# A change to a kernel

A Trainium2 kernel in Tile for eight cores. Each change is traced through the code before it is run; then its result is given, and at the end why.

## The inputs

From the reference program:

~~~python
kernel_name = 'mk_adj_resnorm_d1_adj_r2_dffa20'
_drawn_inputs = setup_float32
def setup_float32(seed: int=0):
    np.random.seed(seed)
    _w = jnp.asarray
    def _rec_inputs():
        import jax
        import jax.numpy as jnp
        _gk = jax.random.key(0)
        x = -0.0002928 + 1 * jax.random.normal(jax.random.fold_in(_gk, 1), (8192, 128), jnp.float32)
        _w = (1.0 + jnp.arange(8192, dtype=jnp.float32)) ** (-0.5)
        _w = _w / _w.mean()
        _pij = jnp.clip(0.000976562 * _w[:, None] * _w[None, :], 0.0, 1.0)
        _a = jax.random.uniform(jax.random.fold_in(_gk, 2), (8192, 8192)) < _pij
        _a = jnp.logical_or(_a, jnp.eye(8192, dtype=bool))
        _af = _a.astype(jnp.float32)
        _af = _af * jax.random.uniform(jax.random.fold_in(_gk, 3), (8192, 8192), jnp.float32, 0.05, 6.10351e-05)
        adj = _af
        return (x, adj)
    x, adj = _rec_inputs()
    def _L0_gnn_setup():
        import jax, jax.numpy as jnp
        import numpy as np
        N_NODES = 8192
        D_FEAT = 128
        key = jax.random.key(0)
        k1, k2, k3, k4 = jax.random.split(key, 4)
        X = jax.random.normal(k1, (N_NODES, D_FEAT), dtype=jnp.float32)
        A_hat = jax.random.uniform(k2, (N_NODES, N_NODES), dtype=jnp.float32) / N_NODES
        w = jax.random.uniform(k3, (N_NODES,), dtype=jnp.float32)
        W_agg = jax.random.normal(k4, (D_FEAT, D_FEAT), dtype=jnp.float32) / np.sqrt(D_FEAT)
        return {'X': X, 'A_hat': A_hat, 'w': w, 'W_agg': W_agg}
    _L0_gnn_all = _L0_gnn_setup()
    _L0_gnn_in = {k: v for k, v in _L0_gnn_all.items() if k in ('w', 'W_agg')}
    del _L0_gnn_all
    return {'x': x, 'adj': adj, 'L0_gnn_w': _L0_gnn_in['w'], 'L0_gnn_W_agg': _L0_gnn_in['W_agg']}
def setup_float32(seed=0):
    import zlib
    import numpy as np
    out = dict(_drawn_inputs(seed))
    spreads = {}
    factors = {}
    for name, (base, spread) in spreads.items():
        noise = np.random.default_rng([zlib.crc32(name.encode()), seed]).standard_normal(out[name].shape)
        drawn = base * np.exp(spread * noise) if base else spread * noise
        out[name] = jnp.asarray(drawn.astype(out[name].dtype))
    for name, factor in factors.items():
        out[name] = (out[name] * factor).astype(out[name].dtype)
    return out
def setup_inputs():
    return {k: jnp.asarray(v).astype(jnp.bfloat16) for k, v in setup_float32(0).items()}
~~~

## The kernel

This version passes the check below.

~~~python
import concourse.bass as bass
import concourse.tile as tile
from concourse import mybir
from concourse.libnrt import (
    PhysicalAddress,
    get_dma_mask_from_physical,
    logical_to_physical_core_id,
)
FP32 = mybir.dt.float32
BF16 = mybir.dt.bfloat16
ALU = mybir.AluOpType
ACTF = mybir.ActivationFunctionType
ENG = mybir.EngineType
N_CORES = 8
N = 8192
D = 128
HALF = N // 2
PAIR_ROWS = 2048
EPS = 1e-5
class Chunk:
    def __init__(self, name, off, units, k):
        self.name, self.off, self.units, self.k = name, off, units, k
        self.n = sum(units)
        self.own, self.p = self.n // 2, self.n // 2 // k
class Direct:
    def __init__(self, name, off, units):
        self.name, self.off, self.units = name, off, units
        self.n = sum(units)
        self.k = self.n // 32
BIG = [Chunk(f"a{i}", 512 * i, (128,) * 4, 2) for i in range(3)]
SMALL = [Chunk("b", 1536, (128, 64, 64), 1), Chunk("c", 1792, (64, 64, 32), 1)]
SHARED = BIG + SMALL
DIRECT = [Direct("d0", 1952, (64,)), Direct("d1", 2016, (32,))]
D_OFF = DIRECT[0].off
D_ROWS = PAIR_ROWS - D_OFF
def input_shard_spec():
    return {"adj": (("core_a", "core_b"), "hbm")}
def route(arm, rank):
    lead = arm.logical - arm.logical % N_CORES
    target = logical_to_physical_core_id(lead + rank, arm.node_id_4, trn_type="TRN2")
    mask = get_dma_mask_from_physical(arm.pa.phys, target)
    return PhysicalAddress.from_phys(target), mask
def arrivals(arm, ranks):
    lead = arm.logical - arm.logical % N_CORES
    total = 0
    for r in ranks:
        src = logical_to_physical_core_id(lead + r, arm.node_id_4, trn_type="TRN2")
        total += get_dma_mask_from_physical(src, arm.pa.phys).bit_count()
    return total
def kernel(tc: tile.TileContext, ins: dict, outs: list) -> None:
    nc = tc.nc
    with (
        tc.sbuf_pool(name="const", bufs=1) as cpool,
        tc.sbuf_pool(name="araw", bufs=20) as apool,
        tc.sbuf_pool(name="work", bufs=3) as work,
        tc.sbuf_pool(name="tp", bufs=3) as tpool,
        tc.psum_pool(name="pagg", bufs=3) as pagg,
        tc.psum_pool(name="pout", bufs=2) as pout,
        tc.psum_pool(name="psig", bufs=1) as psig,
    ):
        part = {
            c.name: cpool.tile([128, c.own], BF16, name=f"part_{c.name}") for c in SHARED
        }
        recv = {
            c.name: cpool.tile([c.p, N_CORES, c.k, D], BF16, name=f"recv_{c.name}") for c in SHARED
        }
        for d in DIRECT:
            recv[d.name] = cpool.tile([128, 2, 4, d.n], BF16, name=f"recv_{d.name}")
            nc.vector.memset(recv[d.name][:], 0.0)
        shared = [t[:] for t in part.values()] + [t[:] for t in recv.values()]
        with (
            tc.collective(
                replica_groups=[list(range(N_CORES))],
                shared_outs=shared,
                sems=2 * len(SHARED) + len(DIRECT),
            ) as cc,
            tc.manual_schedule(
                engines={ENG.DVE, ENG.PE, ENG.Activation, ENG.SP, ENG.Pool}
            ),
        ):
            Body(tc, cc, ins, outs[0], part, recv, cpool, apool, work, tpool, pagg, pout, psig).run()
class Body:
    def __init__(self, tc, cc, ins, out, part, recv, cpool, apool, work, tpool, pagg, pout, psig):
        self.tc, self.nc, self.cc = tc, tc.nc, cc
        self.ins, self.out, self.part, self.recv = ins, out, part, recv
        self.cpool, self.apool, self.work, self.tpool = cpool, apool, work, tpool
        self.pagg, self.pout, self.psig = pagg, pout, psig
        names = [c.name for c in SHARED]
        self.xsem = {n: cc.sems[i] for i, n in enumerate(names)}
        gathered = names + [d.name for d in DIRECT]
        self.gsem = {n: cc.sems[len(names) + i] for i, n in enumerate(gathered)}
        self.hooks = []
        self.y, self.mv, self.rs, self.st, self.po_d = {}, {}, {}, {}, {}
    def setup(self):
        nc, cpool = self.nc, self.cpool
        x, w, wagg = self.ins["x"], self.ins["L0_gnn_w"], self.ins["L0_gnn_W_agg"]
        pid = nc.partition_id()
        h = pid & 1
        pair = nc.s_assert_within(pid >> 1, 0, 3)
        self.h, self.is0 = h, pid == 0
        self.x_sb = [cpool.tile([128, 16, D], BF16, name=f"x_sb{m}") for m in range(2)]
        x_half = x[bass.ds(h * HALF, HALF), :].rearrange("(q m r u) f -> m q r (u f)", q=4, m=2, r=32)
        for m in range(2):
            nc.scalar.dma_start(self.x_sb[m][:], x_half[m])
        w_row = cpool.tile([1, D_ROWS], BF16, name="w_row")
        nc.gpsimd.dma_start(
            w_row[:], w[bass.ds(pair * PAIR_ROWS + D_OFF, D_ROWS)].unsqueeze(0)
        )
        x2row = x[:, :].rearrange("(q k) f -> q (k f)", k=2)
        w2row = w[:].rearrange("(q k) -> q k", k=2)
        base2 = pair * (PAIR_ROWS // 2) + h
        base1 = pair * PAIR_ROWS + h
        nb, na = len(BIG), 128 * len(BIG)
        wo_a = cpool.tile([128, nb, 2], BF16, name="wo_a")
        xo_a = cpool.tile([128, nb, 2 * D], BF16, name="xo_a")
        wo, xo = {}, {}
        for i, c in enumerate(BIG):
            wo[c.name] = wo_a[:, i]
            xo[c.name] = xo_a[:, i].rearrange("p (k f) -> p k f", k=2)
        w_sb = self.w_sb = cpool.tile([D, D], BF16, name="w_sb")
        with nc.allow_non_contiguous_dma(reason="per-row scalars"):
            nc.gpsimd.dma_start(
                wo_a[:], w2row[bass.ds(base2, na, step=2)].rearrange("(s p) k -> p s k", s=nb)
            )
            for c in SMALL:
                t = wo[c.name] = cpool.tile([c.p, 1], BF16, name=f"wo_{c.name}")
                nc.gpsimd.dma_start(t[:], w[bass.ds(base1 + c.off, c.p, step=2)].unsqueeze(1))
            for d in DIRECT:
                t = wo[d.name] = cpool.tile([128, d.k], BF16, name=f"wo_{d.name}")
                nc.gpsimd.dma_start(
                    t[:], bass.AP(tensor=w, offset=d.off, ap=[[PAIR_ROWS, 4], [d.k, 32], [1, d.k]])
                )
        nc.gpsimd.dma_start(w_sb[:], wagg[:, :])
        nc.gpsimd.dma_start(
            xo_a[:], x2row[bass.ds(base2, na, step=2)].rearrange("(s p) c -> p s c", s=nb)
        )
        b, c = SMALL
        for ch in SMALL:
            xo[ch.name] = cpool.tile([ch.p, 1, D], BF16, name=f"xo_{ch.name}")
        nc.gpsimd.dma_start(xo[b.name][:, 0], x[bass.ds(base1 + b.off, b.p, step=2), :])
        self.late = [(xo[c.name][:, 0], x[bass.ds(base1 + c.off, c.p, step=2), :])]
        for d in DIRECT:
            t = xo[d.name] = cpool.tile([128, d.k, D], BF16, name=f"xo_{d.name}")
            rows = [[PAIR_ROWS * D, 4], [d.k * D, 32], [1, d.k * D]]
            self.late.append((t[:], bass.AP(tensor=x, offset=d.off * D, ap=rows)))
        eps_sb = self.eps_sb = cpool.tile([128, 1], FP32, name="eps_sb")
        nc.gpsimd.memset(eps_sb[:], EPS)
        ones = cpool.tile([1, 128], BF16, name="ones")
        nc.gpsimd.memset(ones[:], 1.0)
        self.sg, sn = {}, {}
        sg_a = cpool.tile([128, nb, 2], FP32, name="sg_a")
        sn_a = cpool.tile([128, nb, 2], FP32, name="sn_a")
        nc.scalar.activation(sg_a[:], wo_a[:], ACTF.Sigmoid)
        nc.scalar.activation(sn_a[:], wo_a[:], ACTF.Sigmoid, scale=-1.0)
        for i, c in enumerate(BIG):
            self.sg[c.name], sn[c.name] = sg_a[:, i], sn_a[:, i]
        for c in SMALL:
            t = self.sg[c.name] = cpool.tile([c.p, 1], FP32, name=f"sg_{c.name}")
            nc.scalar.activation(t[:], wo[c.name][:], ACTF.Sigmoid)
        for c in SMALL + DIRECT:
            p = c.p if c in SMALL else 128
            t = sn[c.name] = cpool.tile([p, c.k], FP32, name=f"sn_{c.name}")
            nc.scalar.activation(t[:], wo[c.name][:], ACTF.Sigmoid, scale=-1.0)
        pw = self.psig.tile([128, D_ROWS], FP32, name="pw")
        nc.tensor.matmul(pw[:], lhsT=ones[:], rhs=w_row[:], start=True, stop=True)
        self.s_bc = cpool.tile([128, D_ROWS], FP32, name="s_bc")
        nc.scalar.activation(self.s_bc[:], pw[:], ACTF.Sigmoid)
        warm = cpool.tile([128, 1], FP32, name="warm")
        nc.scalar.activation(warm[:], eps_sb[:], ACTF.Sqrt)
        self.x2, self.yo = {}, {}
        self.xo, self.sn = xo, sn
        for c in SHARED + DIRECT:
            p = 128 if c in DIRECT else c.p
            nc.gpsimd.tensor_scalar(sn[c.name][:], sn[c.name][:], 1.0, None, ALU.add)
            self.x2[c.name] = cpool.tile([p, c.k, D], FP32, name=f"x2_{c.name}")
            if c in DIRECT:
                self.yo[c.name] = cpool.tile([128, c.k, D], BF16, name=f"yo_{c.name}")
            else:
                self.yo[c.name] = self.recv[c.name][:, 0]
        for c in BIG + SMALL[:1]:
            for j in range(c.k):
                nc.gpsimd.tensor_scalar(
                    self.x2[c.name][:, j], xo[c.name][:, j], sn[c.name][:, j : j + 1], None, ALU.mult
                )
    def keep_late(self, c):
        for j in range(c.k):
            self.nc.scalar.activation(
                self.x2[c.name][:, j], self.xo[c.name][:, j], ACTF.Identity,
                scale=self.sn[c.name][:, j : j + 1],
            )
    def swap(self, c, agp):
        for arm in self.tc.SwitchCoreId([ENG.Pool], n=512):
            rank = arm.logical % N_CORES
            pa, mask = route(arm, rank ^ 1)
            self.cc.remote_dma(
                self.part[c.name][:], agp[:, 1 - rank % 2],
                remote_sem=self.xsem[c.name],
                pid=pa.pnc, routing_id=pa.rid, dma_engine_mask=mask,
            )
            self.cc.wait_inc(
                self.xsem[c.name], arrivals(arm, [rank ^ 1]), acquire=[self.part[c.name][:]]
            )
    def gather(self, *chunks):
        for arm in self.tc.SwitchCoreId([ENG.Pool], n=512):
            rank = arm.logical % N_CORES
            for c in chunks:
                dst, sem = self.recv[c.name], self.gsem[c.name]
                if rank == 0:
                    self.cc.wait_inc(sem, arrivals(arm, range(1, N_CORES)), acquire=[dst[:]])
                    continue
                pa, mask = route(arm, 0)
                if c in DIRECT:
                    slot, src = dst[:, rank % 2, rank // 2], dst[:, 0, 0]
                else:
                    slot, src = dst[:, rank], dst[:, 0]
                self.cc.remote_dma(
                    slot, src, remote_sem=sem,
                    pid=pa.pnc, routing_id=pa.rid, dma_engine_mask=mask,
                )
    def load(self, src, cols):
        raw = self.apool.tile([128, cols], BF16, name="raw", tag=f"raw{cols}",
                              bufs=6)
        self.nc.sync.dma_start(raw[:], src)
        return raw
    def group_src(self, row):
        return self.ins["adj"][row : row + 32, :].rearrange("c (q m) -> q c m", q=4)
    def transpose(self, dst, raw, ms):
        pairs = raw[:].bitcast(FP32).rearrange("p (m r b) -> p m b r", m=ms, r=32)
        flat = dst.rearrange("p t c e -> p (t c e)").bitcast(FP32)
        self.nc.vector.transpose(flat.rearrange("p (m b c) -> p m b c", m=ms, b=8), pairs)
    def unit(self, ps, off, n, pieces=1):
        nc, g = self.nc, n // 32
        nt, cols = 32 // pieces, 1024 // pieces
        for m in range(pieces):
            t_sb = self.tpool.tile([128, g, nt // 2, 32, 2], BF16, name="t_sb",
                                   tag=f"t{g}_{pieces}", bufs=5 if g == 4 else 3)
            for i in range(g):
                if self.early:
                    raw = self.early.pop(0)
                else:
                    src = self.group_src(off + 32 * i)
                    raw = self.load(src[:, :, m * cols : (m + 1) * cols], cols)
                self.transpose(t_sb[:, i], raw, 2 // pieces)
                self.groups += 1.0 / pieces
                self.run_hooks()
            for tt in range(nt):
                t = m * nt + tt
                nc.tensor.matmul(
                    ps, lhsT=self.x_sb[t // 16][:, t % 16],
                    rhs=t_sb[:, :, tt // 2, :, tt % 2],
                    start=(t == 0), stop=(t == 31),
                )
    def run_hooks(self):
        while self.hooks and self.hooks[0][0] <= self.groups:
            self.hooks.pop(0)[1]()
    def at(self, lag, fn):
        self.hooks.append((self.groups + lag, fn))
        self.hooks.sort(key=lambda e: e[0])
    def project(self, c, agp):
        nc, p = self.nc, c.p
        po = self.pout.tile([128, 2, D], FP32, name="po")
        for j in range(c.k):
            mine = agp[:, bass.ds(self.h, 1), :].rearrange("f o (p k) -> f (o k) p", k=c.k)[:, j]
            nc.tensor.matmul(po[:p, j], lhsT=mine, rhs=self.w_sb[:], start=True, stop=False)
            other = self.part[c.name][:].rearrange("f (p k) -> f k p", k=c.k)[:, j]
            nc.tensor.matmul(po[:p, j], lhsT=other, rhs=self.w_sb[:], start=False, stop=True)
        z = self.work.tile([128, 2, D], FP32, name="z")
        for j in range(c.k):
            nc.scalar.activation(
                z[:p, j], po[:p, j], ACTF.Relu, scale=self.sg[c.name][:, j : j + 1]
            )
        self.y[c.name] = z
    def bn(self, name, p, j):
        if j == 0:
            self.st[name] = self.work.tile([128, 2, 6], FP32, name=f"st_{name}", bufs=1)
        self.nc.vector.bn_stats(self.st[name][:p, j], self.y[name][:p, j])
    def aggregate(self, name, p, k):
        nc = self.nc
        mv = self.mv[name] = self.work.tile([128, 2, 2], FP32, name=f"mv_{name}", bufs=1)
        rs = self.rs[name] = self.work.tile([128, 2], FP32, name=f"rs_{name}", bufs=1)
        for j in range(k):
            nc.vector.bn_aggr(mv[:p, j], self.st[name][:p, j])
        nc.scalar.activation(rs[:p, :k], mv[:p, :k, 1], ACTF.Sqrt, bias=self.eps_sb[:p])
    def add(self, c):
        z = self.y[c.name]
        self.nc.vector.tensor_tensor(
            z[: c.p, : c.k], z[: c.p, : c.k], self.x2[c.name][:], ALU.add
        )
        self.bn(c.name, c.p, 0)
    def add_rest(self, c):
        for j in range(1, c.k):
            self.bn(c.name, c.p, j)
        self.aggregate(c.name, c.p, c.k)
    def invert(self, name, p, k):
        self.nc.vector.reciprocal(self.rs[name][:p, :k], self.rs[name][:p, :k])
    def normalise(self, c):
        nc, name, k = self.nc, c.name, c.k
        p = 128 if c in DIRECT else c.p
        mv, rs, y = self.mv[name], self.rs[name], self.y[name]
        nb = self.work.tile([128, 2], FP32, name=f"nb_{name}", bufs=1)
        self.invert(name, p, k)
        nc.vector.scalar_tensor_tensor(
            nb[:p, :k], mv[:p, :k, 0], -1.0, rs[:p, :k], ALU.mult, ALU.mult
        )
        for j in range(k):
            nc.scalar.activation(
                self.yo[name][:, j], y[:p, j], ACTF.Identity,
                bias=nb[:p, j : j + 1], scale=rs[:p, j : j + 1],
            )
    def send_out(self, c):
        self.normalise(c)
        self.gather(c)
    def shared_chunk(self, c, lags=(), last=None):
        agp = self.work.tile([128, 2, c.own], BF16, name="agp", tag=f"agp{c.n}", bufs=2)
        done = 0
        for n in c.units:
            ps = self.pagg.tile([128, 128], FP32, name="ps")
            self.unit(ps[:, :n], c.off + done, n)
            half = slice(done // 2, (done + n) // 2)
            evac = self.nc.scalar.copy(
                agp[:, :, half].rearrange("f h (p k) -> f p h k", k=c.k),
                ps[:, :n].rearrange("f (p h k) -> f p h k", h=2, k=c.k),
            )
            done += n
        self.swap(c, agp)
        steps = (
            lambda: self.project(c, agp), lambda: self.add(c), lambda: self.add_rest(c), last
        )
        for lag, fn in zip(lags, steps):
            self.at(lag, lambda fn=fn: fn(c) if fn is last else fn())
        return agp, evac
    def direct_chunk(self, d, pieces):
        ps = self.pagg.tile([128, 128], FP32, name="ps")
        done = 0
        for n in d.units:
            self.unit(ps[:, done : done + n], d.off + done, n, pieces)
            done += n
        return ps
    def direct_evac(self, d, ps):
        ag = self.recv[d.name][:, 0, 0]
        o = d.off - D_OFF
        self.nc.vector.tensor_tensor(ag, ps[:, : d.n], self.s_bc[:, o : o + d.n], ALU.mult)
    def direct_project(self, d):
        nc = self.nc
        po = self.pout.tile([128, d.k, D], FP32, name=f"po_{d.name}", bufs=1)
        for b in range(d.k):
            for hh in range(2):
                lhsT = self.recv[d.name][:, hh].rearrange("f q (i k) -> f k (q i)", k=d.k)[:, b]
                nc.tensor.matmul(
                    po[:, b], lhsT=lhsT, rhs=self.w_sb[:],
                    start=(hh == 0), stop=(hh == 1),
                )
        self.po_d[d.name] = po
    def direct_add(self, d):
        y = self.y[d.name] = self.work.tile([128, d.k, D], FP32, name=f"y_{d.name}", bufs=1)
        self.nc.vector.scalar_tensor_tensor(
            y[:], self.po_d[d.name][:], 0.0, self.x2[d.name][:], ALU.max, ALU.add
        )
    def direct_stats(self, d):
        for j in range(d.k):
            self.bn(d.name, 128, j)
        self.aggregate(d.name, 128, d.k)
    def direct_last(self, d):
        nc = self.nc
        mv, rs, y = self.mv[d.name], self.rs[d.name], self.y[d.name]
        self.invert(d.name, 128, d.k)
        for j in range(d.k):
            nc.vector.tensor_scalar(
                self.yo[d.name][:, j], y[:, j], mv[:, j, 0:1], rs[:, j : j + 1],
                ALU.subtract, ALU.mult,
            )
    def store_shared(self, c, queue):
        w = 2 * c.k * D
        dst = bass.AP(
            tensor=self.out, offset=c.off * D, ap=[[w, c.p], [PAIR_ROWS * D, 4], [1, w]]
        )
        src = self.recv[c.name][:].rearrange("p (q h) k f -> p q (h k f)", h=2)
        return queue.dma_start(dst, src, cond=self.is0)
    def store_direct(self, d):
        dst = bass.AP(
            tensor=self.out, offset=d.off * D,
            ap=[[PAIR_ROWS * D, 4], [d.k * D, 32], [1, d.k * D]],
        )
        self.nc.sync.dma_start(
            dst, self.yo[d.name][:].rearrange("p k f -> p (k f)"), cond=self.is0
        )
    def run(self):
        self.groups = 0.0
        self.early = [self.load(self.group_src(32 * i), 1024) for i in range(4)]
        self.setup()
        a0, a1, a2 = BIG
        b, c = SMALL
        d0, d1 = DIRECT
        self.shared_chunk(a0, (10, 12, 13, 14), self.send_out)
        self.shared_chunk(a1, (10, 12, 13, 14), self.send_out)
        self.shared_chunk(a2, (7, 10, 11, 12), self.send_out)
        agp_b, _ = self.shared_chunk(b)
        self.at(6.4, lambda: self.project(b, agp_b))
        agp_c, evac_c = self.shared_chunk(c)
        ps0 = self.direct_chunk(d0, 2)
        ps1 = self.direct_chunk(d1, 2)
        for dst, src in self.late:
            self.nc.sync.dma_start(dst, src)
        for ch in (c, d0, d1):
            self.keep_late(ch)
        self.add(b)
        self.add_rest(b)
        self.direct_evac(d0, ps0)
        self.normalise(b)
        self.direct_evac(d1, ps1)
        self.project(c, agp_c)
        self.gather(d0, d1)
        self.direct_project(d0)
        self.direct_project(d1)
        self.add(c)
        self.add_rest(c)
        self.direct_add(d0)
        self.normalise(c)
        self.gather(b, c)
        self.direct_stats(d0)
        self.direct_add(d1)
        self.direct_stats(d1)
        self.direct_last(d1)
        self.normalise(d0)
        self.store_shared(a0, self.nc.sync)
        second = self.store_shared(a1, self.nc.sync)
        self.tc.add_manual_dep(
            second.ins, evac_c.ins.name,
            mybir.DependencyInfo(mybir.DependencyClass.Sync, mybir.DependencyReason.DATA),
            reason="stores after the last swap",
        )
        for ch in (a2, b):
            self.store_shared(ch, self.nc.sync)
        self.store_shared(c, self.nc.scalar)
        self.store_direct(d1)
        self.store_direct(d0)
~~~

## The check

Each version is built for the chip and then run in the instruction-level simulator with its race detector on. The run must end, and the outputs must be finite and agree with the reference within bounds. A version can fail by a data race, a semaphore race, a deadlock, NaN or inf, wrong values, a read of memory that it has not written, or a refusal by the build. The simulator fills memory that was never written with NaN and refuses most reads of bytes that still belong to an earlier tile. Tile gives a tile its slot at its first write; tiles of one tag take their slots in the order in which the code first writes them, while other ready work may be reordered; a deadlock over slots is found when the kernel is built. The race detector takes semaphore waits and drains, with what follows from them, as order. Queue order serves between TensorE's matmuls and transposes, except in the row-tile case below; on another engine it does not order a compute instruction's write after an earlier compute instruction's read, whatever the distance. It also counts as data races, when nothing orders them, two engines on one PSUM bank and 32-partition quadrant, reads included; two matmuls from different row tiles of one tiling mode into one bank and quadrant; and two Pool instructions in which different Q7 cores both read or both write the same 16 partitions, the cores being counted from each operand's start partition. A wait on an engine's compute instruction covers its earlier compute instructions. Most reads of SBUF or PSUM bytes last written under another tensor's name are refused, padding included.

## Change 1, to the kernel above

~~~diff
--- before.py
+++ after.py
@@ -169,6 +169,11 @@
         nc.scalar.activation(warm[:], eps_sb[:], ACTF.Sqrt)
         self.x2, self.yo = {}, {}
         self.xo, self.sn = xo, sn
+        self.zsum, self.xsum, self.squares, self.nm = {}, {}, {}, {}
+        for c in BIG:
+            for kind, store in (("zs", self.zsum), ("xs", self.xsum), ("sq", self.squares)):
+                t = store[c.name] = cpool.tile([128, 2], FP32, name=f"{kind}_{c.name}")
+                nc.gpsimd.memset(t[:], 0.0)
         for c in SHARED + DIRECT:
             p = 128 if c in DIRECT else c.p
             nc.gpsimd.tensor_scalar(sn[c.name][:], sn[c.name][:], 1.0, None, ALU.add)
@@ -178,15 +183,13 @@
             else:
                 self.yo[c.name] = self.recv[c.name][:, 0]
         for c in BIG + SMALL[:1]:
-            for j in range(c.k):
-                nc.gpsimd.tensor_scalar(
-                    self.x2[c.name][:, j], xo[c.name][:, j], sn[c.name][:, j : j + 1], None, ALU.mult
-                )
-    def keep_late(self, c):
+            self.keep(c)
+    def keep(self, c):
         for j in range(c.k):
             self.nc.scalar.activation(
                 self.x2[c.name][:, j], self.xo[c.name][:, j], ACTF.Identity,
                 scale=self.sn[c.name][:, j : j + 1],
+                accum_out=self.xsum[c.name][:, j : j + 1] if c in BIG else None,
             )
     def swap(self, c, agp):
         for arm in self.tc.SwitchCoreId([ENG.Pool], n=512):
@@ -267,7 +270,8 @@
         z = self.work.tile([128, 2, D], FP32, name="z")
         for j in range(c.k):
             nc.scalar.activation(
-                z[:p, j], po[:p, j], ACTF.Relu, scale=self.sg[c.name][:, j : j + 1]
+                z[:p, j], po[:p, j], ACTF.Relu, scale=self.sg[c.name][:, j : j + 1],
+                accum_out=self.zsum[c.name][:, j : j + 1] if c in BIG else None,
             )
         self.y[c.name] = z
     def bn(self, name, p, j):
@@ -281,6 +285,31 @@
         for j in range(k):
             nc.vector.bn_aggr(mv[:p, j], self.st[name][:p, j])
         nc.scalar.activation(rs[:p, :k], mv[:p, :k, 1], ACTF.Sqrt, bias=self.eps_sb[:p])
+    def big_add(self, c):
+        nc, k = self.nc, c.k
+        z = self.y[c.name]
+        nc.gpsimd.tensor_tensor(z[:], z[:], self.x2[c.name][:], ALU.add)
+        nm = self.nm[c.name] = self.work.tile([128, 2], FP32, name="nm")
+        nc.gpsimd.tensor_tensor(nm[:], self.zsum[c.name][:], self.xsum[c.name][:], ALU.add)
+        nc.gpsimd.tensor_scalar(nm[:], nm[:], -1.0 / D, None, ALU.mult)
+    def big_var(self, c):
+        nc, k = self.nc, c.k
+        junk = self.work.tile([128, 2, D], BF16, name="junk")
+        ss = self.squares[c.name]
+        for j in range(k):
+            nc.scalar.activation(
+                junk[:, j], self.y[c.name][:, j], ACTF.Square,
+                bias=self.nm[c.name][:, j : j + 1], accum_out=ss[:, j : j + 1],
+            )
+        nc.scalar.activation(ss[:], ss[:], ACTF.Sqrt, bias=self.eps_sb[:], scale=1.0 / D)
+    def big_out(self, c):
+        nc = self.nc
+        for j in range(c.k):
+            nc.gpsimd.tensor_scalar(
+                self.yo[c.name][:, j], self.y[c.name][:, j], self.nm[c.name][:, j : j + 1],
+                self.squares[c.name][:, j : j + 1], ALU.add, ALU.divide,
+            )
+        self.gather(c)
     def add(self, c):
         z = self.y[c.name]
         self.nc.vector.tensor_tensor(
@@ -310,7 +339,7 @@
     def send_out(self, c):
         self.normalise(c)
         self.gather(c)
-    def shared_chunk(self, c, lags=(), last=None):
+    def shared_chunk(self, c, lags=()):
         agp = self.work.tile([128, 2, c.own], BF16, name="agp", tag=f"agp{c.n}", bufs=2)
         done = 0
         for n in c.units:
@@ -324,10 +353,11 @@
             done += n
         self.swap(c, agp)
         steps = (
-            lambda: self.project(c, agp), lambda: self.add(c), lambda: self.add_rest(c), last
+            lambda: self.project(c, agp), lambda: self.big_add(c),
+            lambda: self.big_var(c), lambda: self.big_out(c),
         )
         for lag, fn in zip(lags, steps):
-            self.at(lag, lambda fn=fn: fn(c) if fn is last else fn())
+            self.at(lag, fn)
         return agp, evac
     def direct_chunk(self, d, pieces):
         ps = self.pagg.tile([128, 128], FP32, name="ps")
@@ -369,12 +399,13 @@
                 self.yo[d.name][:, j], y[:, j], mv[:, j, 0:1], rs[:, j : j + 1],
                 ALU.subtract, ALU.mult,
             )
-    def store_shared(self, c, queue):
-        w = 2 * c.k * D
+    def store_shared(self, c, queue, lo=0, hi=None):
+        w, hi = 2 * c.k * D, hi or c.p
         dst = bass.AP(
-            tensor=self.out, offset=c.off * D, ap=[[w, c.p], [PAIR_ROWS * D, 4], [1, w]]
-        )
-        src = self.recv[c.name][:].rearrange("p (q h) k f -> p q (h k f)", h=2)
+            tensor=self.out, offset=c.off * D + lo * w,
+            ap=[[w, hi - lo], [PAIR_ROWS * D, 4], [1, w]],
+        )
+        src = self.recv[c.name][lo:hi].rearrange("p (q h) k f -> p q (h k f)", h=2)
         return queue.dma_start(dst, src, cond=self.is0)
     def store_direct(self, d):
         dst = bass.AP(
@@ -391,9 +422,9 @@
         a0, a1, a2 = BIG
         b, c = SMALL
         d0, d1 = DIRECT
-        self.shared_chunk(a0, (10, 12, 13, 14), self.send_out)
-        self.shared_chunk(a1, (10, 12, 13, 14), self.send_out)
-        self.shared_chunk(a2, (7, 10, 11, 12), self.send_out)
+        self.shared_chunk(a0, (10, 11, 12, 13))
+        self.shared_chunk(a1, (10, 11, 12, 13))
+        self.shared_chunk(a2, (7, 8, 9, 9))
         agp_b, _ = self.shared_chunk(b)
         self.at(6.4, lambda: self.project(b, agp_b))
         agp_c, evac_c = self.shared_chunk(c)
@@ -402,7 +433,7 @@
         for dst, src in self.late:
             self.nc.sync.dma_start(dst, src)
         for ch in (c, d0, d1):
-            self.keep_late(ch)
+            self.keep(ch)
         self.add(b)
         self.add_rest(b)
         self.direct_evac(d0, ps0)
@@ -422,14 +453,14 @@
         self.direct_stats(d1)
         self.direct_last(d1)
         self.normalise(d0)
-        self.store_shared(a0, self.nc.sync)
-        second = self.store_shared(a1, self.nc.sync)
+        self.store_shared(a0, self.nc.sync, 0, 64)
+        second = self.store_shared(a0, self.nc.sync, 64, 128)
         self.tc.add_manual_dep(
             second.ins, evac_c.ins.name,
             mybir.DependencyInfo(mybir.DependencyClass.Sync, mybir.DependencyReason.DATA),
             reason="stores after the last swap",
         )
-        for ch in (a2, b):
+        for ch in (a1, a2, b):
             self.store_shared(ch, self.nc.sync)
         self.store_shared(c, self.nc.scalar)
         self.store_direct(d1)
~~~

### Trace

1. The diff, hunk by hunk.
   - `setup`: nine const tiles `zs_/xs_/sq_` [128,2] FP32 with Pool memsets; dicts `zsum, xsum, squares, nm`.
   - `keep` replaces the Pool multiply and `keep_late`: x2 for a0–a2 and b is now made on ScalarE, with `accum_out` into `xsum` for BIG.
   - `project`: the Relu gets `accum_out` into `zsum` for BIG.
   - New `big_add`, `big_var`, `big_out`: work tags `nm` and `junk`; they write z, `squares` and recv slot 0.
   - `shared_chunk`: new steps, `last` removed.
   - `store_shared`: partition bounds `lo, hi`.
   - `run`: new lags, `keep_late` renamed, a0 store split, the manual dependence moved to its second half.

2. Names and first writes in `setup`. Does `keep(c)` meet a missing entry? `self.xsum` is filled for all of BIG before the `SHARED + DIRECT` loop, which fills `self.x2`; only then comes `for c in BIG + SMALL[:1]`. `self.xo, self.sn = xo, sn` precedes both. `c in BIG` compares by identity, so b, c, d0 and d1 get `None`. In that loop `sn` is a [p,k] FP32 tile or, for BIG, a slice of `sn_a`; `scale=sn[:, j:j+1]` is a [128,1] pointer, a form ACTIVATE takes. `xo` comes from Pool-queue DMAs issued above. Every byte has a writer.

3. Setup cycle between ScalarE and Pool. Pool waits for the Sigmoid of `sn` before `sn += 1`; ScalarE `keep` waits for that add. All sigmoids and `warm` are earlier in ScalarE code; the `eps_sb` memset on which `warm` waits precedes Pool's first wait on ScalarE. The new memsets have no input. No cycle.

4. Accumulators: could a sum be doubled or left at a partial value? `xsum` column j is written by one activation per chunk, `zsum` column j by one Relu, `squares` column j by one Square. Each tile was zeroed, so adding onto the destination and overwriting it give the same sum. The Trainium skill says the accumulator output adds fp32 results along the free dim, so the BF16 `junk` does not round the squares' sum. `accum_out` itself is FP32, so no low-precision destination is asked for.

5. Arithmetic. z = relu(sg·po), summed into `zsum`; x2 = xo·sn, summed into `xsum`. `nm = -(zsum + xsum)/128`, the negative mean of y = z + x2. `big_var` gives sum((y+nm)²), then `Sqrt(ss/128 + eps)`. `big_out` computes (y + nm) / std. The earlier form was y·rs − mean·rs with rs = 1/std. Same result, with the same biased variance.
   Sigmoid is positive, so its place inside Relu is harmless. The two scalars of `big_out` are both FP32 [128,1].

6. Legality on Pool. `z[:]` and `x2` are both [128,2,128] FP32 in SBUF, `nm`, `zsum` and `xsum` [128,2], recv slot 0 is SBUF BF16. None is PSUM, which Pool may not touch; the Relu that reads `po` stays on ScalarE. `ALU.divide` as the second op of a Pool `tensor_scalar`: the Trainium skill does not list Pool's ALU ops, so this stays a small residual risk. All Pool operands start at partition 0, so core k sees 16k..16k+15 in each instruction; no two cores share partitions.

7. Order across engines in one chunk. ScalarE Relu writes z, Pool adds in place, Pool makes `nm`, ScalarE reads z and `nm`, writes `ss`, then takes Sqrt in place, Pool reads z, `nm` and `ss`, writes recv slot 0. Each hand-over goes through a tile, so tracked reads and writes generate the waits, including ScalarE's own `ss` read after write and Pool's own `nm` read after write. `manual_schedule` is used for the order; nothing printed turns tracking off. The remote send in `gather` now reads bytes that Pool compute wrote: `src = dst[:, 0]` is a named read of the recv tile after the `tensor_scalar` writes, hence a wait on completion. Queue order alone would not do here, yet it is not what carries it. On rank 0 the peers land in slots 1..7, disjoint from slot 0; `acquire=[dst[:]]` precedes the stores.

8. Hook timing by hand. a0 ends at groups 16: hooks 26, 27, 28, 29. a1 ends at 32: hooks 42, 43, 44, 45. a2 ends at 48: hooks 55, 56, 57, 57. The sort is stable on the key and `big_var` is appended first, so it precedes `big_out`. b ends at 56, c at 61, d0 at 63 by halves, d1 at 64. `project(b)` at 62.4 fires at 62.5. No hook is left unrun.

9. Could Pool's queue lock? Its order: swap a0, big_add a0, big_out a0, gather a0, swap a1, big_add a1, big_out a1, gather a1, swap a2, big_add a2 (at 56, inside b's last unit), swap b, big_out a2, gather a2, swap c, then gather(d0, d1) and gather(b, c).
   - big_add a2 needs `project(a2)`, whose PE and ScalarE work waits on swap a2, earlier on Pool.
   - swap b needs the evacuation of b on ScalarE, issued before `big_var(a2)` at 57.
   - `big_var(a2)` needs only big_add a2, ahead of swap b; big_out a2 then needs `big_var(a2)`.
   Every edge points backwards in the code. All cores run this order, and rank 0's gather waits only on sends that the others issue before their next swap, so no cross-core cycle arises. Swap and gather semaphores keep one use each, with unchanged counts.

10. Slots. z (bufs 3) gets five tiles: b's takes a0's slot, c's takes a1's; a0 and a1 are last read by `big_out` at 29 and 45, ahead of 62.5 and the tail. `nm` and `junk` have three tiles for three slots each. `po` (bufs 2) is still freed by Relu. agp512 for a2 waits for swap a0 and the project at 26, both before its first write. Growth is about 2 KiB less the dropped BIG statistics, against large free room; no sum needed.

11. Stores. For a0, p=128, k=2, w=512. The first half writes offset 0, [[512,64],[2048·128,4],[1,512]] from recv[0:64]; the second starts at 64·512 from recv[64:128]. Together they cover the old pattern once. Shapes match: [64,4,512] each side. Other callers get `lo=0, hi=c.p`, including c with 80. `second` depends on `evac_c`, a ScalarE instruction far earlier, with SP holding only loads in front, so it adds no cycle. a1 waits behind it on SP, gated by its own gather.

12. Leftovers. `mv`, `rs` and `st` are absent for BIG, but `normalise`, `add` and `add_rest` are now called only for b and c, and the direct paths make their own. `send_out` is unreferenced. `self.at(lag, fn)` binds each lambda to its call's own `c` and `agp`.

13. Weighing. No certain or possible fault was reached. The riskiest access is the remote send of recv slot 0 straight after Pool's divide; it closes on the tracked dependence from `self.yo[c.name][:, j]` to `src = dst[:, 0]`. The residual doubt is the builder's view of `ALU.divide` on Pool. The forecast is a pass.

Verdict before the run: it passes the check (chance of passing: 86 in 100).

### Result

The version was refused by the build.

~~~text
AssertionError: tensor_scalar on nc.gpsimd: op0=add and op1=divide must each be one of bypass, add, subtract, mult, max, min, is_equal, is_gt, is_ge, is_le, is_lt, the Pool engine's TENSOR_SCALAR op set (neuron-cc: NCC_IXCG966 "Instruction engine check failed (Pool)"; a bit-vector op pair is a Vector-engine-only form there, NCC_IBIR766). not_equal and the bit-vector ops run on nc.vector.tensor_scalar; divide, pow, mod and abs_max on neither engine's tensor_scalar
~~~

## Trying a fix

Step 6 left ALU.divide on Pool open; the message closes it: op1=divide in the tensor_scalar of big_out lies outside the listed set, while op0=add is in it. Pool needs a reciprocal to multiply by; nc.vector.reciprocal, which invert already uses, can supply it in big_out, the only place printed with divide.

~~~diff
--- before.py
+++ after.py
@@ -305,8 +305,9 @@
     def big_out(self, c):
         nc = self.nc
+        nc.vector.reciprocal(self.squares[c.name][:], self.squares[c.name][:])
         for j in range(c.k):
             nc.gpsimd.tensor_scalar(
                 self.yo[c.name][:, j], self.y[c.name][:, j], self.nm[c.name][:, j : j + 1],
-                self.squares[c.name][:, j : j + 1], ALU.add, ALU.divide,
+                self.squares[c.name][:, j : j + 1], ALU.add, ALU.mult,
             )
         self.gather(c)
~~~

Both ops on Pool are now in the listed set, and (y + nm) times 1/std is the same result. The reciprocal adds one VectorE hand-over between the ScalarE square root and Pool; it waits only on work issued earlier, also for a2 at group 57, so no cycle arises, and it needs no new tile. What remains is a second fault that the refusal hid, in the accumulator outputs or the moved order, which weighs moderately. Chance of passing: 84 in 100.

The patched version passed the check.

The run confirms that the reciprocal on VectorE and `ALU.mult` on Pool cure the fault for the check; it shows nothing of a chip, where the patched version was not run. The accumulators, the Pool work and the lags all stay. Given up is the single division, and VectorE's queue now waits for the Sqrt before its later transposes. At the end of `big_var` the reciprocal would wait on the same Sqrt; that placement was not run.

## Why change 1 failed

Each engine's `tensor_scalar` takes only ops of its own set, and on Pool the build tests both ops when the instruction is made. The rule comes from the message alone, which bars the division from the Vector engine's `tensor_scalar` too, so moving the line there would not have served. Before the change, the kernel's Pool `tensor_scalar` calls used only `ALU.add` or `ALU.mult`, each with `None`, and `invert` took the reciprocal on VectorE.

On a chip. The build refuses this version, so no program exists and nothing reaches a chip.

The trace in hindsight. Step 6 reached the deciding operand and left it as "a small residual risk"; step 13 repeated the doubt and still forecast a pass. The code gave a hint: the kernel took Sqrt and then `reciprocal` in `invert` before it scaled by the inverse deviation, and no `ALU.divide` stood anywhere before the change. The list itself comes only from the message.

Step 9 is wrong on one point. It has rank 0's gather waiting in Pool's order. In fact `cc.wait_inc` by default executes nothing and holds no engine; later accesses to the acquired buffers wait. The finding of no cycle is not overturned, and the patched version keeps that Pool order.

Step 10's "about 2 KiB" is fair: per partition, nine const tiles take 72 bytes, `nm` 24 and `junk` 1536 before padding, 1632 in all, and 1920 once each tile is padded to 32 bytes.

Two side remarks of the trace are inexact. Step 11 says that SP holds only loads in front of `second`, but the first half of a0's store stands there too. Step 12 says that `normalise` is called only for b and c, but `run` also calls `self.normalise(d0)`; d0's `mv` and `rs` come from `direct_stats`, so no entry is missing.

To carry over. When a change puts a `tensor_scalar` on the Pool or the Vector engine, check each ALU op against that engine's allowed set; `divide` is refused in the `tensor_scalar` of both, and a reciprocal on VectorE followed by a `mult` can take its place.
